# A change to a kernel

A Trainium2 kernel in raw Bass. Each change is traced through the code before it is run; then its result is given, and at the end why.

## The inputs

From the reference program:

~~~python
kernel_name = 'mk_prb_d1_jaxref_r4_b26716'
_drawn_inputs = setup_inputs
def setup_inputs(seed: int=0):
    np.random.seed(seed)
    _w = jnp.asarray
    def _L0_attn_setup():
        import jax, jax.numpy as jnp
        import numpy as np
        import math
        D_MODEL = 512
        NUM_HEADS = 16
        HEAD_DIM = D_MODEL // NUM_HEADS
        key = jax.random.key(seed)
        k_x, k_wqkv, k_bqkv, k_wo, k_bo = jax.random.split(key, 5)
        B, S = (2, 512)
        scale = 1.0 / math.sqrt(D_MODEL)
        return {'x': jax.random.normal(k_x, (B, S, D_MODEL), dtype=jnp.float32), 'w_qkv': jax.random.normal(k_wqkv, (3 * D_MODEL, D_MODEL), dtype=jnp.float32) * scale, 'b_qkv': jax.random.normal(k_bqkv, (3 * D_MODEL,), dtype=jnp.float32) * 0.01, 'w_out': jax.random.normal(k_wo, (D_MODEL, D_MODEL), dtype=jnp.float32) * scale, 'b_out': jax.random.normal(k_bo, (D_MODEL,), dtype=jnp.float32) * 0.01}
    _L0_attn_in = _L0_attn_setup()
    def _L0_ffn_setup():
        import jax, jax.numpy as jnp
        import numpy as np
        HIDDEN = 512
        INTER = 1408
        B, S = (2, 512)
        def _ternary(key, shape):
            return jax.random.randint(key, shape, -1, 2).astype(jnp.float32)
        key = jax.random.key(seed)
        ks = jax.random.split(key, 7)
        x = jax.random.normal(ks[0], (B, S, HIDDEN), dtype=jnp.float32)
        gate_w = _ternary(ks[1], (INTER, HIDDEN))
        up_w = _ternary(ks[2], (INTER, HIDDEN))
        down_w = _ternary(ks[3], (HIDDEN, INTER))
        gate_s = jax.random.uniform(ks[4], (INTER,), minval=0.01, maxval=0.1, dtype=jnp.float32)
        up_s = jax.random.uniform(ks[5], (INTER,), minval=0.01, maxval=0.1, dtype=jnp.float32)
        down_s = jax.random.uniform(ks[6], (HIDDEN,), minval=0.01, maxval=0.1, dtype=jnp.float32)
        return {'x': x, 'gate_w': gate_w, 'up_w': up_w, 'down_w': down_w, 'gate_s': gate_s, 'up_s': up_s, 'down_s': down_s}
    _L0_ffn_in = _L0_ffn_setup()
    _d = {'L0_attn_x': _L0_attn_in['x'], 'L0_attn_w_qkv': _L0_attn_in['w_qkv'], 'L0_attn_b_qkv': _L0_attn_in['b_qkv'], 'L0_attn_w_out': _L0_attn_in['w_out'], 'L0_attn_b_out': _L0_attn_in['b_out'], 'L0_ffn_gate_w': _L0_ffn_in['gate_w'], 'L0_ffn_up_w': _L0_ffn_in['up_w'], 'L0_ffn_down_w': _L0_ffn_in['down_w'], 'L0_ffn_gate_s': _L0_ffn_in['gate_s'], 'L0_ffn_up_s': _L0_ffn_in['up_s'], 'L0_ffn_down_s': _L0_ffn_in['down_s']}
    _x0 = _d['L0_attn_x']
    _d['L0_attn_x'] = jax.random.normal(jax.random.fold_in(jax.random.key(seed), 1), (16, 512, 512), dtype=_x0.dtype)
    del _x0
    return _d
def setup_inputs(seed=0):
    import zlib
    import numpy as np
    out = dict(_drawn_inputs(seed))
    spreads = {}
    factors = {'L0_attn_b_qkv': 8.0, 'L0_attn_b_out': 8.0}
    for name, (base, spread) in spreads.items():
        noise = np.random.default_rng([zlib.crc32(name.encode()), seed]).standard_normal(out[name].shape)
        drawn = base * np.exp(spread * noise) if base else spread * noise
        out[name] = jnp.asarray(drawn.astype(out[name].dtype))
    for name, factor in factors.items():
        out[name] = (out[name] * factor).astype(out[name].dtype)
    return out
~~~

## The kernel

This version passes the check below. Parts that the changes do not touch are left out, as marked.

~~~python
from contextlib import ExitStack
import math
import concourse.bass as bass
from concourse import mybir
F32 = mybir.dt.float32
F16 = mybir.dt.float16
I32 = mybir.dt.int32
ALU = mybir.AluOpType
ACT = mybir.ActivationFunctionType
AX = mybir.AxisListType.X
P = 128
B, S, D = 16, 512, 512
H, HD = 16, 32
FF = 1408
EPS = 1e-5
DC = D // P
TT = S // P
NT = FF // P
E3 = 3 * D
HG = P // HD
HC = HD + 2
OW = 2 * HC
HSHIFT = 2.0 ** -7
SUM_SHIFT = 2.0 ** -14
MASK = -2.0 ** 100
NOMAX = 2.0 ** 126
UNITS = [(kind, 2 * pair + e) for pair in range(2) for kind, e in
         (("U3", 0), ("U20", 0), ("U3", 1), ("U20", 1), ("U1", 0))]
NU = len(UNITS)
NCH = 2 * NU
# ... lines 31 to 37 stand in the diff
        return [(g, 3, 0)]
    if kind == "U20":
        return [(g, 0, 0), (g, 2, P)]
    return [(g, 1, 0), (g + 1, 1, 2 * P)]
def pieces(s):
    return [(jj, g, qt, jj * 512 + col) for jj in range(2) for g, qt, col in regions(s // 2)]
PIECES_UNTIL = [sum(len(pieces(i)) for i in range(s + 1)) for s in range(NCH)]
PLAN = [
    "v2*3 v3*3", "v0*3 v1*3", "q1*3 k1*3", "g0*2 u0*2 g1*2", "o0*3 o1*3", "o2*3 o3*3", "u1*2 g2*2 u2*2",
    "g3*2 u3*2 g4*2", "q2*3 k2*3", "u4*2 g5*2 u5*2", "g6*2 u6*2 g7*2", "u7*2 g8*2 u8*2", "q3*3 k3*3",
    "g9*2 u9*2 g10*2", "u10*2 d0*4", "d1*4 d0*2", "d1*2 d2*4", "d2*2 r0*3", "s0*3 d3*2", "d3*4",
]
PLAN_NONE = ["q0*3 k0*3 v2*3 v3*3 v0*3 v1*3 q1*3 k1*3 q2*3 k2*3 q3*3 k3*3"]
PLAN_FIRST = [
# ... lines 52 to 59 stand in the diff
def has(mode, kind):
    if kind in "obf":
        return mode != "first"
    if kind == "D":
        return mode == "tail"
    if kind in "rsyYxRnl":
        return mode in ("first", "mid")
    return mode != "tail"
TAIL_SLOTS = len(PLAN_TAIL)
def o_rank(mode, t):
    return TILE_ORDER.index(t) if mode == "tail" else t
BEFORE = {"first": "none", "mid": "mid", "last": "mid", "tail": "last"}
def lay_out(mode):
    items, seen, placed, ends = [], {}, {}, {}
    for s, text in enumerate(PLANS[mode]):
        parts = []
        for word in text.split():
            name, count = word.split("*")
            if has(mode, name[0]):
                parts += [(name[0], int(name[1:]))] * int(count)
        for i, item in enumerate(parts):
            place = s, min(i // 2, 2)
            if item not in seen:
                seen[item] = 0
                items.append(item)
            placed.setdefault(place, []).append((items.index(item), seen[item]))
            seen[item] += 1
            if seen[item] == PARTS[item[0]]:
                ends.setdefault(place, []).append(items.index(item))
    assert all(seen[kind, i] == PARTS[kind] for kind, i in items)
    return items, placed, ends
MODES = ("none", "first", "mid", "last", "tail")
ITEMS, PLACED, ENDS = ({m: lay_out(m)[i] for m in MODES} for i in range(3))
assert len(ITEMS["mid"]) % 3 == 0
BASE = {"none": -len(ITEMS["first"]) - len(ITEMS["none"]), "first": -len(ITEMS["first"]), "mid": 0, "last": 0,
        "tail": len(ITEMS["last"])}
def bank_of(mode, n):
    return 5 + (BASE[mode] + n) % 3
def bank_at(mode, kind, i):
    return bank_of(mode, ITEMS[mode].index((kind, i)))
DVE_MID = [
    "| | v2 |", "v3 | | |", "| v0 v1 | q1 |", "| k1 | g0 u0 |", "g1 | | o0 |", "o1 | | o2 |", "o3 | | u1 |",
    "g2 | u2 | g3 |", "u3 | g4 | q2 |", "| k2 | u4 |", "y0 g5 | | u5 g6 u6 | y1 y2 y3 Y0", "g7 | | u7 g8 |",
    "u8 | | q3 |", "| | k3 g9 u9 |", "| g10 | u10 |", "| | |", "d0 | | d1 |", "| | d2 |", "| r0 | s0 |", "| | d3 |",
]
DVE_FIRST = [
    "O0 h8 h9 | | j0 | j1", "h10 j2 | | S0 | j3 g0 h11", "j4 j5 u0 | | g1 F0 |", "| u1 | | g2 u2",
    "| | w0 w1 g3 | u3", "| w2 | y0 g4 | w3 u4 y1", "w4 | | g5 | u5 w5 y2 y3", "| | Y0 g6 | u6 w6", "| w7 | g7 u7 |",
    "| | g8 e0 u8 |", "| e1 | g9 | u9 e2", "| | F1 B0 |", "g10 u10 | C0 | |", "| | d0 |", "| | d1 |", "| | |",
    "| | d2 |", "| | |", "| r0 | |", "| s0 | d3 |",
]
ACT_MID = [
    "| | | v2 |", "v3 | | | v0 |", "v1 q1 | | | |", "k1 | | g0 | |", "u0 g1 | | | |", "| | | |", "| | | g2 u1 |",
    "| | u2 g3 | g4 |", "u3 | q2 | | k2 |", "| | | u4 g5 |", "| | g6 u5 | |", "u6 g7 | g8 | | u7 |",
    "| | q3 u8 | x0 |", "g9 k3 | x1 | | |", "u9 g10 | x2 x3 | | u10 |", "| | | |", "| | | |", "| | | |",
    "r0 | s0 | | |", "| | | |",
]
ACT_FIRST = [
    "h9 h10 h11 | | | |", "g0 | | | |", "g1 | | u0 | |", "| | g2 | | w0 u1 w1 g3", "u2 | w2 | | | g4",
    "u3 w3 | | w4 | | w5", "g5 u4 | | | g6 u5 | w6 w7", "| | | |", "u6 | g7 | | u7 |", "g8 | | | |",
    "g9 u8 | | | | x0 x1", "u9 | | g10 | | x2 x3", "u10 | | | |", "| | | |", "| | | |", "| | | |", "| | | |",
    "| | | r0 |", "| | | s0 |", "| | | |",
]
POOL_MID = [
    "| | b0 b1", "| | b2 b3", "| | f0 f1", "| | f2 f3", "u0 | |", "| |", "| | u1", "u2 | |", "u3 | |", "| | u4",
    "u5 | |", "u6 R0 n0 n1 | | u7", "n2 n3 | |", "u8 l0 | |", "u9 | u10 l1 |", "l2 l3 | |", "| |", "| |", "| |",
    "| |",
]
POOL_FIRST = [
# ... lines 129 to 140 stand in the diff
}
STEPS = dict(DVE=4, ACT=5, POOL=3)
def read_places(engine, mode):
    places = {}
    for s, text in enumerate(TABLES[mode][engine]):
        parts = text.split("|")
        assert len(parts) == STEPS[engine]
        for place, part in enumerate(parts):
            places[s, place] = [(w[0], int(w[1:])) for w in part.split() if has(mode, w[0])]
    return places
READ_PLACES = {(e, m): read_places(e, m) for e in STEPS for m in ("first", "mid", "last", "tail")}
V_COUNT = {2: 1, 3: 2, 0: 3, 1: 4}
PER = dict(
    qk_ready=2 * DC, qk_hi=2 * DC, qk_lo=2 * DC, v_ready=TT, v_hi=TT, v_lo=TT,
    s_ready=NU, s_max=PIECES_UNTIL[-1], exp_done=2 * NCH, p_hi=NCH, p_lo=NCH, pt0=16 * NCH, pt1=16 * NCH,
    pv_ready=NCH, o_sum=NCH, o_recip=NCH, o_norm=NCH, o_hi=NCH, o_lo=NCH, turned01=32, turned23=32,
    gate_ready=NT, up_ready=NT, tanh_done=NT, gated=NT, hidden=NT, h_hi=NT, h_lo=NT,
    down_ready=TT, ffn_scaled=TT, proj_ready=TT, out_added=TT, x_plus_bias=TT, x_plus_ffn=TT,
    res_loaded=16, out_stored=16 * TT, x_loaded=16, x_turned=16 * TT,
    ln_stats=TT, ln_moments=TT, ln_vareps=1, ln_rstd=1, ln_norm=TT, ln_hi=TT, ln_lo=TT,
)
def at(b, name, n):
    return b * PER[name] + n
QKV, GATE, UP, OUT, DOWN = range(5)
BLOCKS = [3 * DC, NT, NT, DC, NT]
WB = 512
LAG = 4
GROUPS, AT_BLOCK = [], {}
def lay_group(i, *blocks):
    GROUPS.append((i, len(AT_BLOCK), len(blocks)))
    for n in blocks:
        AT_BLOCK[i, n] = len(AT_BLOCK)
for n in range(0, 3 * DC, 2):
    lay_group(QKV, n, n + 1)
for n in range(0, NT, 2):
    for i in (GATE, UP):
        lay_group(i, *range(n, min(n + 2, NT)))
for n in range(0, DC, 2):
    lay_group(OUT, n, n + 1)
for n in range(0, NT, 2):
    lay_group(DOWN, *range(n, min(n + 2, NT)))
GROUPS_OF = [[n for n, g in enumerate(GROUPS) if g[0] == i] for i in range(5)]
OUTS_GROUPS = GROUPS_OF[OUT] + GROUPS_OF[DOWN]
MAX_COL = {QKV: 0, "hidden": 1, GATE: 2, UP: 3, OUT: 4, DOWN: 5, "bias": 6}
SMALLS = 3 * DC + 2 * NT
UNFLAGGED = 4
SUM_LO_CHUNKS = (2, 9)
def groups_until(*kinds):
    return max(max(GROUPS_OF[i]) for i in kinds) + 1
def ready_with(i, n):
    return max(k for k, (_, first, _) in enumerate(GROUPS) if first <= AT_BLOCK[i, n]) + 1
NONE_DVE = ("m0 m1 q0 m2 m3 k0 m4 m5 v2 m6 v3 m7 m8 v0 m9 m10 v1 m11 M0 q1 X0 k1 h0 h1 q2 h2 h3 k2 h4 h5 q3 h6 k3 "
            "h7").split()
NONE_ACT = "q0 k0 v2 v3 v0 t0 t1 v1 t2 t3 q1 t4 t5 k1 h0 h1 t6 q2 h2 h3 t7 k2 h4 h5 q3 h6 h7 k3 h8".split()
FFN_IN_MAX_ITEM = 8
def block_program(nc, x, w_qkv, gate, up, w_out, down, smalls, b_out, down_s, out):
    with ExitStack() as ctx:
        def sb(name, shape, dt=F32):
            return ctx.enter_context(nc.sbuf_tensor(name, shape, dt))
        n_weights = 2 * WB * len(AT_BLOCK)
        n_h = 2 * NT * S
        memory = sb("memory", [P, n_weights + n_h], F16)
        qk = sb("qk", [P, DC, 2, 2, S], F16)
        vv = sb("vv", [P, TT, H, OW], F16)
        p32 = sb("p32", [P, 2, CW])
# ... lines 206 to 208 left out
        region_a = sb("region_a", [P, 2 * TT * D], F16)
        region_b = sb("region_b", [P, TT, D])
        ffn_out = sb("ffn_out", [P, TT, D])
        o_hl = sb("o_hl", [P, DC, TT, 2, P], F16)
# ... lines 213 to 226 left out
        identity = sb("identity", [P, P])
        ones = sb("ones", [P, P])
# ... lines 229 to 238 left out
        stats = sb("stats", [P, TT, 6])
        moments = sb("moments", [P, TT, 2])
        vareps = sb("vareps", [P, TT])
        minus_half = sb("minus_half", [P, TT])
        rstd = sb("rstd", [P, TT])
        ps = ctx.enter_context(nc.psum_tensor("ps", [P, 8, 512], F32))
        o_t = region_a[:, :].rearrange("p (c t w n) -> p c t w n", c=DC, t=TT, w=2)
        x_hl = region_a[:, :].rearrange("p (t w n) -> p t w n", w=2, t=TT)
        x_in = res = region_b
        h_all = memory[:, n_weights:].rearrange("p (i w n) -> p i w n", i=NT, w=2)
        bv_hl = ffn_out[:, 0:2, :].rearrange("p t n -> p (t n)").bitcast(F16)[:, 0:2 * DC * P]\
            .rearrange("p (w c n) -> p w c n", w=2, c=DC)
        def h_t(w, f, toks=slice(0, S)):
            return h_all[:, NT - 1 - f, w, toks]
        def area(offset, n):
            return memory[:, offset:offset + n]
        def part_of(w, first_block, n):
            return area(2 * WB * first_block, 2 * WB * n).rearrange("p (j w n) -> p j w n", w=2, n=WB)[:, :, w, :]
        def float32_of(first_block, n):
            return area(2 * WB * (first_block + LAG), 2 * WB * n).bitcast(F32)
        turned_max = ps[0:2, 4, 0:P]
        spread_two = ps[:, 4, P:P + 2]
        summed_lo = ps[0:1, 4, 510:512]
        def weight(i, w, n, col, width):
            start = 2 * WB * AT_BLOCK[i, n] + WB * w + col
            return memory[:, start:start + width]
        def o_slot(i, n):
            return ps[:, 4, i * OW:i * OW + n]
        def o_halves(n):
            return ps[:, 4, 0:n * OW].rearrange("p (s two c) -> p s c two", two=2, c=HC)[:, :, 0:HD + 1, :]
        def o_sums(n):
            return ps[:, 4, 4 * OW:4 * OW + n * (HD + 1)].rearrange("p (s c) -> p s c", c=HD + 1)
        def o_dst(s, w):
            kind, g = UNITS[s // 2]
            cols = slice(2 * HD * (s % 2), 2 * HD * (s % 2) + 2 * HD)
            if kind == "U3":
                return o_hl[:, g, 2:3, w, cols].rearrange("p t (j d) -> p j t d", d=HD)
            if kind == "U20":
                return o_hl[:, g, 0:2, w, cols].rearrange("p t (j d) -> p j t d", d=HD)
            return o_hl[:, g:g + 2, 3, w, cols].rearrange("p e (j d) -> p j e d", d=HD)
        def o_src(s):
            n = len(pieces(s))
            return o32[:, s % 2, 0:n, :].rearrange("p (j e) d -> p j e d", j=2)
        sem = {n: ctx.enter_context(nc.semaphore(n)) for n in PER}
        weights_loaded = [ctx.enter_context(nc.semaphore(f"weights_loaded{i}")) for i in range(5)]
        qkv_loaded = [ctx.enter_context(nc.semaphore(f"qkv_loaded{k}")) for k in range(3)]
        smalls_loaded = ctx.enter_context(nc.semaphore("smalls_loaded"))
        gate_loaded_last = ctx.enter_context(nc.semaphore("gate_loaded_last"))
        up_loaded_last = ctx.enter_context(nc.semaphore("up_loaded_last"))
        qkv_max = ctx.enter_context(nc.semaphore("qkv_max"))
        ffn_in_max = ctx.enter_context(nc.semaphore("ffn_in_max"))
        outs_sums = ctx.enter_context(nc.semaphore("outs_sums"))
        max_found = ctx.enter_context(nc.semaphore("max_found"))
        qkv_batch = ctx.enter_context(nc.semaphore("qkv_batch"))
        ffn_in_batch = ctx.enter_context(nc.semaphore("ffn_in_batch"))
        outs_batch = ctx.enter_context(nc.semaphore("outs_batch"))
        max_turned = ctx.enter_context(nc.semaphore("max_turned"))
        scaling = ctx.enter_context(nc.semaphore("scaling"))
        two_spread = ctx.enter_context(nc.semaphore("two_spread"))
        lo_summed = ctx.enter_context(nc.semaphore("lo_summed"))
        qkv_scaled = ctx.enter_context(nc.semaphore("qkv_scaled"))
        ffn_in_scaled = ctx.enter_context(nc.semaphore("ffn_in_scaled"))
        outs_scaled = ctx.enter_context(nc.semaphore("outs_scaled"))
        w_hi_done = ctx.enter_context(nc.semaphore("w_hi_done"))
        w_lo_done = ctx.enter_context(nc.semaphore("w_lo_done"))
        ffn_lo_parts = ctx.enter_context(nc.semaphore("ffn_lo_parts"))
        ffn_lo_found = ctx.enter_context(nc.semaphore("ffn_lo_found"))
        down_lo_parts = ctx.enter_context(nc.semaphore("down_lo_parts"))
        down_lo_found = ctx.enter_context(nc.semaphore("down_lo_found"))
        flags_done = ctx.enter_context(nc.semaphore("flags_done"))
        consts_done = ctx.enter_context(nc.semaphore("consts_done"))
        bv_split = ctx.enter_context(nc.semaphore("bv_split"))
        bias_ready = ctx.enter_context(nc.semaphore("bias_ready"))
        bias_folded = ctx.enter_context(nc.semaphore("bias_folded"))
        wait_over = {e: ctx.enter_context(nc.semaphore(f"wait_over_{e}")) for e in ("dve", "pool", "sp")}
        block = ctx.enter_context(nc.Block())
        N_CONSTS = 9
        N_QKV_SCALED = 6
        N_FFN_IN_SCALED = 4
        def bank_user(mode, n):
            if n >= 3:
                return ITEMS[mode][n - 3], 0
            if mode == "none":
                return None, 0
            return ITEMS[BEFORE[mode]][n - 3], int(mode != "first")
        def row_of(b, kind):
            return b - 1 if kind in "oD" else b + 1 if kind in "rs" else b
        def qk_count(kind, t):
            return 2 * t + (kind in "ks") + 1
        @block.sync
        def _(sp):
            sp.dma_start(x_in[:, :, :], x[0].rearrange("(t p) n -> p t n", p=P)).then_inc(sem["x_loaded"], 16)
            def load_run(dst, src, done):
                sp.dma_start(dst, src).then_inc(done, 16)
            sp.dma_start(smalls_in[:, :], smalls).then_inc(smalls_loaded, 16)
            for k in range(3):
                load_run(float32_of(AT_BLOCK[QKV, DC * k], DC), w_qkv[:, k * DC * WB:(k + 1) * DC * WB], qkv_loaded[k])
            def turned_pairs(i):
                return memory[:, 2 * WB * (AT_BLOCK[GATE, 0] + LAG):2 * WB * (AT_BLOCK[GATE, 0] + LAG + 2 * (NT - 1))]\
                    .bitcast(F32).rearrange("p (n two m) -> p n two m", two=2, m=2 * WB)[:, :, int(i == UP), :]
            def load_turned(i, src, done, done_last):
                load_run(turned_pairs(i), src[:, 0:(NT - 1) * WB].rearrange("p (n m) -> p n m", m=2 * WB), done)
                load_run(float32_of(AT_BLOCK[i, NT - 1], 1), src[:, (NT - 1) * WB:NT * WB], done_last)
            def turn_x(b):
                for t in range(TT):
                    sp.wait_ge(sem["ln_lo"], at(b, "ln_lo", t + 1)).then_inc(wait_over["sp"], 1)
                    sp.dma_start_transpose(
                        x_t[:, :, :, t * P:(t + 1) * P].rearrange("p w c n -> p (w c) n"),
                        x_hl[:, t, :, :].rearrange("p w n -> p (w n)")).then_inc(sem["x_turned"], 16)
            turn_x(0)
            load_turned(GATE, gate, weights_loaded[GATE], gate_loaded_last)
            load_turned(UP, up, weights_loaded[UP], up_loaded_last)
            load_run(float32_of(AT_BLOCK[OUT, 0], DC), w_out, weights_loaded[OUT])
            load_run(float32_of(AT_BLOCK[DOWN, 0], NT), down, weights_loaded[DOWN])
            for dst, src in [(bout_bc[:, :], b_out.partition_broadcast(P)),
                             (downs_bc[:, :], down_s.partition_broadcast(P))]:
                sp.dma_start(dst, src, allow_slow_non_contiguous=True).then_inc(smalls_loaded, 16)
            def turn_o(c, name):
                sp.dma_start_transpose(o_t[:, c, :, :, :].rearrange("p t w n -> p (t w) n"),
                                       o_hl[:, c, :, :, :].rearrange("p t w n -> p (t w n)"))\
                  .then_inc(sem[name], 16)
            def turn_o_tiles(tiles):
                for c in (2, 3):
                    sp.dma_start_transpose(o_t[:, c, tiles, :, :].rearrange("p t w n -> p (t w) n"),
                                           o_hl[:, c, tiles, :, :].rearrange("p t w n -> p (t w n)"))\
                      .then_inc(sem["turned23"], 16)
            def period(b, mode):
                cur, prev, nxt = mode != "tail", mode != "first", mode in ("first", "mid")
                for s in range(NCH if cur else TAIL_SLOTS):
                    if s == 0 and not prev:
                        sp.wait_ge(sem["ln_lo"], at(b, "ln_lo", TT))
                        sp.dma_start(x_in[:, :, :], x[b + 1].rearrange("(t p) n -> p t n", p=P))\
                          .then_inc(sem["x_loaded"], 16)
                    if s == 0 and prev and cur:
                        sp.wait_ge(sem["ln_lo"], at(b, "ln_lo", TT))
                        sp.dma_start(res[:, :, :], x[b - 1].rearrange("(t p) n -> p t n", p=P))\
                          .then_inc(sem["res_loaded"], 16)
                    if s in (0, 1) and not cur:
                        sp.wait_ge(sem["o_lo"], at(b - 1, "o_lo", NCH - 2 + 2 * s)).then_inc(wait_over["sp"], 1)
                        turn_o_tiles((slice(0, TT - 1), slice(TT - 1, TT))[s])
                    if s == 2 and prev and cur:
                        sp.wait_ge(sem["o_lo"], at(b - 1, "o_lo", NCH)).then_inc(wait_over["sp"], 1)
                        turn_o(2, "turned23")
                        turn_o(3, "turned23")
                    if s in ((5, 6) if cur else (1, 2)) and prev:
                        half = s - (5 if cur else 1)
                        for n in range(2 * half, 2 * half + 2):
                            t = n if cur else TILE_ORDER[n]
                            sp.wait_ge(sem["out_added"], at(b - 1, "out_added", n + 1))
                            sp.dma_start(out[b - 1].rearrange("(t p) n -> p t n", p=P)[:, t, :], res[:, t, :])\
                              .then_inc(sem["out_stored"], 16)
                    if s == 8 and cur and prev and not nxt:
                        sp.wait_ge(sem["out_stored"], at(b - 1, "out_stored", 16 * TT))
                        sp.dma_start(res[:, :, :], x[b].rearrange("(t p) n -> p t n", p=P))\
                          .then_inc(sem["res_loaded"], 16)
                    if s == 8 and nxt and prev:
                        sp.wait_ge(sem["out_stored"], at(b - 1, "out_stored", 16 * TT))
                        sp.dma_start(x_in[:, :, :], x[b + 1].rearrange("(t p) n -> p t n", p=P))\
                          .then_inc(sem["x_loaded"], 16)
                    if s == (15 if prev else 13) and nxt:
                        sp.wait_ge(sem["up_ready"], at(b, "up_ready", NT)).then_inc(wait_over["sp"], 1)
                        turn_x(b + 1)
                    if s == 18 and cur:
                        if nxt:
                            sp.wait_ge(sem["x_turned"], at(b + 1, "x_turned", 16 * TT)).then_inc(wait_over["sp"], 1)
                        else:
                            sp.wait_ge(sem["proj_ready"], at(b - 1, "proj_ready", TT)).then_inc(wait_over["sp"], 1)
                        sp.wait_ge(sem["o_lo"], at(b, "o_lo", NCH // 2)).then_inc(wait_over["sp"], 1)
                        turn_o(0, "turned01")
                        turn_o(1, "turned01")
                    if cur:
                        i, name = s % 2, f"pt{s % 2}"
                        if s >= 2:
                            sp.wait_ge(sem["pv_ready"], at(b, "pv_ready", s - 1)).then_inc(wait_over["sp"], 1)
                        elif prev:
                            sp.wait_ge(sem["pv_ready"], at(b - 1, "pv_ready", NCH + s - 1))\
                              .then_inc(wait_over["sp"], 1)
                        sp.wait_ge(sem["p_hi"], at(b, "p_hi", s + 1)).then_inc(wait_over["sp"], 1)
                        sp.dma_start_transpose(p_t[:, i, 0, :, :], phl[:, i, 0, :]).then_inc(sem[name], 16)
                        sp.wait_ge(sem["p_lo"], at(b, "p_lo", s + 1)).then_inc(wait_over["sp"], 1)
                        sp.dma_start_transpose(p_t[:, i, 1, :, :], phl[:, i, 1, :]).then_inc(sem[name], 16)
            period(0, "first")
            with nc.Fori(1, B - 1, engines=type(mybir.ALL_ENGINES)([sp.engine]), hint_back_edge=True) as b:
                period(b, "mid")
            period(B - 1, "last")
            period(B, "tail")
            sp.wait_ge(sem["out_stored"], B * PER["out_stored"])
        @block.tensor
        def _(pe):
            def mm(o, l, r, start, stop):
                return nc.tensor.matmul(o, lhsT=l, rhs=r, start=start, stop=stop, skip_group_check=True)
            has_lo = {}
            def qk_part(bank, kind, t, k):
                a, v = [(0, 0), (1, 0), (0, 1)][k]
                block = DC if kind in "ks" else 0
                for c in range(DC):
                    last = mm(ps[:, bank, :], weight(QKV, a, block + c, t * P, P), x_t[:, v, c, :],
                              k == 0 and c == 0, k == 2 and c == DC - 1)
                if k == 2:
                    last.then_inc(sem["qk_ready"], 1)
            def v_part(bank, t, k):
                a, v = [(0, 0), (1, 0), (0, 1)][k]
                for c in range(DC):
                    last = mm(ps[:, bank, :], x_t[:, v, c, t * P:(t + 1) * P], weight(QKV, a, 2 * DC + c, 0, D),
                              k == 0 and c == 0, k == 2 and c == DC - 1)
                if k == 2:
                    last.then_inc(sem["v_ready"], 1)
            def ffn_part(bank, i, f, k, name, flagged):
# ... lines 447 to 459 left out
            def down_part(b, bank, t, k):
                toks = slice(t * P, (t + 1) * P)
                w, tiles = [(0, range(0, 4)), (0, range(4, 8)), (1, range(0, 4)), (1, range(4, 8)),
# ... lines 463 to 467 left out
                for i in tiles:
# ... lines 469 to 485 left out
                if user is None:
                    return
                kind, i = user
                r, m = row_of(b - ago, kind), BEFORE[mode] if ago else mode
                if kind == "v":
                    pe.wait_ge(sem["v_lo"], at(r, "v_lo", V_COUNT[i]))
                elif kind == "g":
                    pe.wait_ge(sem["gated"], at(r, "gated", i + 1))
                elif kind == "u":
                    pe.wait_ge(sem["hidden"], at(r, "hidden", i + 1))
                elif kind == "o":
                    pe.wait_ge(sem["out_added"], at(r, "out_added", o_rank(m, i) + 1))
                elif kind in "dD":
                    pe.wait_ge(sem["ffn_scaled"], at(r, "ffn_scaled", i + 1))
                else:
                    pe.wait_ge(sem["qk_lo"], at(r, "qk_lo", qk_count(kind, i)))
            def scores(b, mode, u):
                kind, g = UNITS[u]
                last_group = regions(u)[-1][0]
                pe.wait_ge(sem["qk_lo"], at(b, "qk_lo", 2 * last_group + 2))
                if u:
                    pe.wait_ge(sem["s_max"], at(b, "s_max", PIECES_UNTIL[2 * u - 1]))
                elif mode != "first":
                    pe.wait_ge(sem["s_max"], at(b - 1, "s_max", PIECES_UNTIL[-1]))
                for group, qt, col in regions(u):
                    w = (qt + 1) * P
                    for n, (a, v) in enumerate([(0, 0), (1, 0), (0, 1)]):
                        for j in range(HG):
                            rows = slice(j * HD, (j + 1) * HD)
                            last = mm(ps[:, j, col:col + w], qk[rows, group, 0, a, qt * P:(qt + 1) * P],
                                      qk[rows, group, 1, v, 0:w], n == 0, n == 2)
                last.then_inc(sem["s_ready"], 1)
            def values(r, s):
                if s == 0:
                    pe.wait_ge(sem["v_lo"], at(r, "v_lo", TT))
                    if isinstance(r, int) and r == 0:
                        pe.wait_ge(outs_scaled, 3)
                if s:
                    pe.wait_ge(sem["o_norm"], at(r, "o_norm", s))
                elif not (isinstance(r, int) and r == 0):
                    pe.wait_ge(sem["o_norm"], at(r - 1, "o_norm", NCH))
                if isinstance(r, int) and r == 0 and s in SUM_LO_CHUNKS:
                    sum_lo(SUM_LO_CHUNKS.index(s))
                pe.wait_ge(sem[f"pt{s % 2}"], at(r, f"pt{s % 2}", 32 * (s // 2 + 1)))
                for i, (jj, g, qt, col) in enumerate(pieces(s)):
                    h = HG * g + 2 * (s % 2) + jj
                    for kt in range(qt + 1):
                        j = col // P + kt
                        mm(o_slot(i, OW), p_t[:, s % 2, 0, j, :], vv[:, kt, h, :], kt == 0, False)
                        last = mm(o_slot(i, HC), p_t[:, s % 2, 1, j, :], vv[:, kt, h, 0:HC], False, kt == qt)
                last.then_inc(sem["pv_ready"], 1)
            def turn_max(nth):
                pe.wait_ge((qkv_batch, ffn_in_batch, outs_batch)[nth], (1, 2, 2)[nth])
                nc.tensor.matmul(turned_max, lhsT=amax[:, 2 * nth:2 * nth + 2], rhs=identity[:, :], start=True,
                                 stop=True, skip_group_check=True).then_inc(max_turned, 1)
            def spread(nth):
                pe.wait_ge(scaling, 4 * nth + 4)
                nc.tensor.matmul(spread_two, lhsT=ones[0:2, :], rhs=diagonal[:, nth, :], start=True, stop=True,
                                 skip_group_check=True).then_inc(two_spread, 1)
            def sum_lo(col):
                pe.wait_ge((ffn_lo_found, down_lo_found)[col], 1)
                nc.tensor.matmul(summed_lo[:, col:col + 1], lhsT=lo_max[:, col:col + 1], rhs=ones[:, 0:1], start=True,
                                 stop=True, skip_group_check=True).then_inc(lo_summed, 1)
            def read_flag(col):
                pe.wait_ge(flags_done, col + 1)
# ... lines 551 to 557 stand in the diff
            pe.wait_ge(sem["x_turned"], at(0, "x_turned", 16 * TT))
            for n, (kind, i) in enumerate(ITEMS["none"]):
                if n == FFN_IN_MAX_ITEM:
                    turn_max(1)
                pe.wait_ge(w_lo_done, ready_with(QKV, DC * "qkv".index(kind) + DC - 1))
                bank_free(0, "none", n)
                for k in range(3):
                    if kind == "v":
                        v_part(bank_of("none", n), i, k)
                    else:
                        qk_part(bank_of("none", n), kind, i, k)
                    if n == FFN_IN_MAX_ITEM and k == 1:
                        spread(1)
            def period(b, mode):
                cur, prev, nxt = mode != "tail", mode != "first", mode in ("first", "mid")
                def fill(s, place):
                    for n, k in PLACED[mode].get((s, place), []):
                        kind, i = ITEMS[mode][n]
                        bank = bank_of(mode, n)
                        if mode == "first" and k == 0 and kind in "gu":
                            pe.wait_ge(w_lo_done, ready_with(UP if kind == "u" else GATE, i))
                        if mode == "first" and k == 0 and (kind, i) == ("g", UNFLAGGED):
                            has_lo["gate, up"] = read_flag(0)
                        if k == 0:
                            bank_free(b, mode, n)
                        if mode == "first" and k == 0 and (kind, i) == ("d", 0):
                            pe.wait_ge(w_lo_done, groups_until(DOWN))
                            has_lo["down"] = read_flag(1)
                            pe.wait_ge(bv_split, 2 * DC)
                            for j, (a, v) in enumerate([(0, 0), (1, 0), (0, 1)]):
                                for c in range(DC):
                                    last = mm(ps[:, bank, :], bv_hl[:, a, c, :], weight(OUT, v, c, 0, D),
                                              j == 0 and c == 0, j == 2 and c == DC - 1)
                            last.then_inc(bias_ready, 1)
                            pe.wait_ge(bias_folded, 1)
                        if kind == "v":
                            v_part(bank, i, k)
                        elif kind in "qkrs":
                            if kind == "r" and k == 0:
                                pe.wait_ge(sem["x_turned"], at(b + 1, "x_turned", 16 * TT))
                            qk_part(bank, kind, i, k)
                        elif kind == "g":
                            ffn_part(bank, GATE, i, k, "gate_ready", mode != "first" or i >= UNFLAGGED)
                        elif kind == "u":
                            ffn_part(bank, UP, i, k, "up_ready", mode != "first" or i >= UNFLAGGED)
                        elif kind == "d":
                            down_part(b, bank, i, k)
                        elif kind == "D":
                            down_part(b - 1, bank, i, k)
                        else:
                            if i == 0 and k == 0:
                                pe.wait_ge(sem["turned01"], at(b - 1, "turned01", 32))
                                pe.wait_ge(sem["turned23"], at(b - 1, "turned23", 32))
                            elif i == 1 and k == 0 and not cur:
                                pe.wait_ge(sem["turned23"], at(b - 1, "turned23", 64))
                            project(bank, i, k)
                for s in range(NCH if cur else TAIL_SLOTS):
                    if cur and s % 2 == 0:
                        scores(b, mode, s // 2)
                    if mode == "first" and s == 1:
                        turn_max(2)
                    fill(s, 0)
                    fill(s, 1)
                    if mode == "first" and s == 1:
                        spread(2)
                    if s >= LAG_V and cur:
                        values(b, s - LAG_V)
                    elif s < LAG_V and prev:
                        values(b - 1, NCH + s - LAG_V)
                    fill(s, 2)
            period(0, "first")
            with nc.Fori(1, B - 1, engines=type(mybir.ALL_ENGINES)([pe.engine]), hint_back_edge=True) as b:
                period(b, "mid")
            period(B - 1, "last")
            period(B, "tail")
        @block.scalar
        def _(act):
            def ln_hi(b, t):
                act.wait_ge(sem["ln_norm"], at(b, "ln_norm", t + 1))
                nc.scalar.copy(x_hl[:, t, 0, :], x_in[:, t, :]).then_inc(sem["ln_hi"], 1)
            def split_hi(n):
                i, block, count = GROUPS[n]
                if n >= 2:
                    act.wait_ge(w_lo_done, n - 1)
                nc.scalar.activation(part_of(0, block, count),
                                     float32_of(block, count).rearrange("p (j n) -> p j n", n=WB), ACT.Copy,
                                     scale=inv[:, MAX_COL[i]:MAX_COL[i] + 1]).then_inc(w_hi_done, 1)
            def qk_hi(r, bank, kind, t):
                act.wait_ge(sem["qk_ready"], at(r, "qk_ready", qk_count(kind, t)))
                tile = t + (DC if kind in "ks" else 0)
                nc.scalar.activation(qk[:, t, int(kind in "ks"), 0, :], ps[:, bank, :], ACT.Identity,
                                     bias=bqkv[:, tile:tile + 1]).then_inc(sem["qk_hi"], 1)
            def v_hi(b, bank, t):
                act.wait_ge(sem["v_ready"], at(b, "v_ready", V_COUNT[t]))
                if t < 2 and not (isinstance(b, int) and b == 0):
                    act.wait_ge(sem["pv_ready"], at(b - 1, "pv_ready", NCH))
                nc.scalar.copy(vv[:, t, :, 0:HD], ps[:, bank, :].rearrange("p (h d) -> p h d", h=H))\
                    .then_inc(sem["v_hi"], 1)
            for t in range(TT):
                ln_hi(0, t)
            def junk(k):
                return region_a[:, k % 2 * 2 * WB:(k % 2 + 1) * 2 * WB]
            def sum_out(nth):
                n = OUTS_GROUPS[nth]
                i, block, count = GROUPS[n]
                act.wait_ge(weights_loaded[i], 16)
                if nth >= 2:
                    act.wait_ge(outs_sums, nth - 1)
                nc.scalar.activation(junk(nth)[:, 0:count * WB].rearrange("p (j n) -> p j n", n=WB),
                                     float32_of(block, count).rearrange("p (j n) -> p j n", n=WB), ACT.Abs,
                                     accum_out=group_max[:, n:n + 1]).then_inc(outs_sums, 1)
            def split_ffn_in(n):
                if n == 0:
                    act.wait_ge(ffn_in_scaled, N_FFN_IN_SCALED)
                split_hi(groups_until(QKV) + n)
            act.wait_ge(qkv_scaled, 1)
            for n in GROUPS_OF[QKV]:
                split_hi(n)
            act.wait_ge(qkv_scaled, N_QKV_SCALED)
            for token in NONE_ACT:
                kind, i = token[0], int(token[1:])
                if kind == "v":
                    v_hi(0, bank_at("none", kind, i), i)
# ... lines 681 to 686 left out
            def period(b, mode):
# ... lines 688 to 736 left out
                def o_hi(r, s):
# ... lines 738 to 740 left out
                    if s == NCH // 2 and r is b and prev:
                        act.wait_ge(sem["turned23"], at(b - 1, "turned23", 32))
# ... lines 743 to 765 left out
        def _(dve):
# ... lines 767 to 775 left out
            def power_of_two(nth, done, shift=1.0):
                cols = slice(2 * nth, 2 * nth + 2)
                peak, power = top[:, nth:nth + 1], top_two[:, nth:nth + 1]
                dve.wait_ge(max_turned, nth + 1)
                v.tensor_reduce(peak, turned_max, AX, ALU.max).then_inc(scaling, 1)
# ... lines 781 to 786 left out
                v.tensor_scalar(diagonal[:, nth, :], identity[0:2, 0:2], power, None, ALU.mult).then_inc(scaling, 1)
                dve.wait_ge(two_spread, nth + 1)
                v.reciprocal(inv[:, cols], spread_two).then_inc(done, 2)
                v.tensor_copy(two[:, cols], spread_two).then_inc(done, 1)
                dve.wait_ge(done, 3)
# ... lines 792 to 866 left out
            def ln_variance(b):
                for t in range(TT):
                    dve.wait_ge(sem["ln_stats"], at(b, "ln_stats", t + 1)).then_inc(wait_over["dve"], 1)
                    v.bn_aggr(moments[:, t, :], stats[:, t, :]).then_inc(sem["ln_moments"], 1)
                dve.wait_ge(sem["ln_moments"], at(b, "ln_moments", TT))
# ... lines 872 to 882 left out
            for t in range(TT):
# ... lines 884 to 886 left out
            for t in range(TT):
# ... lines 888 to 1035 left out
        def _(pool):
# ... lines 1037 to 1046 left out
            g.memset(ones[:, :], 1.0).then_inc(consts_done, 1)
            g.memset(identity[:, :], 1.0).then_inc(consts_done, 1)
            for n, sign in enumerate((1, -1)):
                pool.wait_ge(consts_done, 7 + n)
                g.affine_select(out=identity[:, :], in_=identity[:, :], compare_op=ALU.is_ge, fill=0.0, base=0,
# ... lines 1052 to 1064 left out
            for t in range(TT):
# ... lines 1066 to 1143 left out
~~~

## The check

Each version is built for the chip and then run in the instruction-level simulator with its race detector on. The run must end, and the outputs must be finite and agree with the reference within bounds. A version can fail by a data race, a semaphore race, a deadlock, NaN or inf, wrong values, a read of memory that it has not written, or a refusal by the build. The simulator fills memory that was never written with NaN and refuses most reads of bytes that still belong to an earlier tile.

## Change 1, to the kernel above

~~~diff
--- before.py
+++ after.py
@@ -31,7 +31,7 @@
 CW = 1024
 CB = CW // P
 LAG_V = 2
-PE_PAD = 6
+PE_PAD = 38
 def regions(unit):
     kind, g = UNITS[unit]
     if kind == "U3":
@@ -52,8 +52,8 @@
     "", "g0*2 u0*2", "g1*2 u1*2", "g2*2 u2*2", "g3*2 u3*2", "g4*2 u4*2", "g5*2 u5*2", "g6*2 u6*2", "g7*2 u7*2",
     "g8*2 u8*2", "g9*2 u9*2", "g10*2 u10*2", "d0*4", "d0*2 d1*2", "d1*4", "d2*4", "d2*2", "r0*3", "s0*3 d3*2", "d3*4",
 ]
-PLAN_LAST = PLAN[:16] + ["d1*2 d2*2", "d2*2", "d2*2", ""]
-PLAN_TAIL = ["D3*6", "o0*3 o2*3", "o3*3 o1*3"]
+PLAN_LAST = PLAN[:14] + ["u10*2 d0*2", "d0*2", "d0*2", "d1*2", "d1*2", "d1*2"]
+PLAN_TAIL = ["D2*6 D3*1", "D3*5 o0*3", "o2*3 o3*3 o1*3"]
 PLANS = {"none": PLAN_NONE, "first": PLAN_FIRST, "mid": PLAN, "last": PLAN_LAST, "tail": PLAN_TAIL}
 PARTS = dict(v=3, q=3, k=3, r=3, s=3, g=2, u=2, o=3, d=6, D=6)
 TILE_ORDER = [0, 2, 3, 1]
@@ -129,12 +129,12 @@
     "| |", "| |", "u0 | |", "u1 | |", "u2 | |", "u3 | |", "u4 | |", "u5 R0 n0 | |", "u6 n1 | |", "u7 | | n2",
     "u8 | | n3", "u9 | |", "u10 | l0 | l1 l2 l3", "| |", "| |", "| |", "| |", "| |", "| |", "| |",
 ]
-DVE_LAST = [text.replace("d3", "") for text in DVE_MID]
+DVE_LAST = DVE_MID[:16] + ["| | |", "d0 | | |", "| | |", "| | | d1"]
 POOL_LAST = list(POOL_MID)
 POOL_LAST[10:14] = [text + f" c{t}" for t, text in enumerate(POOL_MID[10:14])]
-DVE_TAIL = ["| | | D3", "| | o0 | o2", "o3 o1 | | |"]
+DVE_TAIL = ["| | | D2", "| | | D3", "o0 o2 o3 o1 | | |"]
 ACT_TAIL = ["| | | |"] * 3
-POOL_TAIL = ["f0 f1 f2 | | f3", "| |", "| |"]
+POOL_TAIL = ["f0 f1 | | f2", "| | f3", "| |"]
 TABLES = {
     "first": dict(DVE=DVE_FIRST, ACT=ACT_FIRST, POOL=POOL_FIRST), "mid": dict(DVE=DVE_MID, ACT=ACT_MID, POOL=POOL_MID),
     "last": dict(DVE=DVE_LAST, ACT=ACT_MID, POOL=POOL_LAST), "tail": dict(DVE=DVE_TAIL, ACT=ACT_TAIL, POOL=POOL_TAIL),
@@ -551,7 +551,7 @@
                 return pe.value_load(lo_flag[0:1, col:col + 1].bitcast(I32))
             pe.wait_ge(consts_done, N_CONSTS)
             for _ in range(PE_PAD):
-                nc.tensor.matmul(turned_max, lhsT=ones[:, 0:2], rhs=identity[:, :], start=True, stop=True,
+                nc.tensor.matmul(turned_max[:, 0:2], lhsT=ones[:, 0:2], rhs=identity[:, 0:2], start=True, stop=True,
                                  skip_group_check=True)
             turn_max(0)
             spread(0)
~~~

### Trace

1. Diff in order.
- `PE_PAD` goes from 6 to 38; it counts the opening matmuls on PE.
- `PLAN_LAST` keeps `PLAN[:14]`, spreads d0 and d1 over slots 14 to 19, and drops d2. `PLAN_TAIL` becomes D2, D3, o0, o2, o3, o1. This touches banks 5 to 7, `down_ready`, `ffn_scaled` and `proj_ready`.
- `DVE_LAST` reads d0 at slot 17 place 0 and d1 at slot 19 place 3.
- `DVE_TAIL` reads D2 in slot 0, D3 in slot 1, and all four o tiles at slot 2 place 0.
- `POOL_TAIL` moves f2 to slot 0 place 2 and f3 to slot 1 place 2.
- The padding matmul narrows to `turned_max[:, 0:2]` with `identity[:, 0:2]`, in bank 4.

2. Layout counts. Slot 14 `u10*2 d0*2` gives u10 place 0 and d0 place 1; slots 15 and 16 give d0 two more parts each, so d0 has 6. Slots 17 to 19 give d1 6. In the tail, D2 has 6, D3 has 1+5, and each o has 3, so `seen == PARTS` holds. `PLAN_LAST` has 14+6 = 20 slots and `DVE_LAST` has 16+4 = 20, equal to NCH. The tail tables have 3 entries each, equal to `TAIL_SLOTS`.

3. Does the changed length break bank rotation? ITEMS["last"] holds 4 v, 6 q/k, 22 g/u, 4 o, d0 and d1: 38 items. The mid list has 42, still a multiple of 3. u10 is item 35 (bank 5+35%3 = 7), d0 is 36 (bank 5), d1 is 37 (bank 6). `BASE["tail"]` is 38, so D2 takes bank 7, D3 bank 5, o0 bank 6, o2 bank 7, o3 bank 5, o1 bank 6. `bank_user` gives, through `ITEMS[...][n - 3]`, u10, d0, d1, D2, D3, o0. Each previous user has the same bank, so the rotation is continuous although 38 is no multiple of 3.

4. Are the reuse waits for the right counts? With b = 16 in the tail, the first three have ago 1 and row 15. D2 waits `hidden` at u10, count 11; D3 waits `ffn_scaled` 1; o0 waits `ffn_scaled` 2. o2 has user D2 with ago 0, and `row_of` maps D to row 15, `ffn_scaled` 3. o3 waits 4. o1 waits `out_added` at `o_rank("tail", 0) + 1` = 1. DVE scales in the order d0, d1, D2, D3, so these counts match the tiles. A matmul starting in a bank follows its reader's completion, which is the bank guard the Trainium skill's PSUM page asks for. No collision appears.

5. Accumulation groups: D3 part 0 runs in tail slot 0 and its other parts in slot 1. Values(19) comes between, but writes bank 4. D2 in bank 7 has finished. D3 is alone in bank 5, so no other start flag clears its bits. In the last block, d0 stretches over scores for units 8 and 9, which write banks up to 3. It keeps its bits too.

6. Does a DVE read block something PE needs for d0 or d1? PE completes d0 at slot 16 place 0, before values(14); DVE reads it in slot 17. PE completes d1 at slot 19 place 0, before values(17); DVE reads it at slot 19 place 3. PE banks in the last block need only users u9 for d0 and g10 for d1, whose reads stand in slots 13 and 14. No cycle there.

7. Tail slot 0: PE does D2 parts 0 to 3, values(18), D2 parts 4 and 5, then D3 part 0. DVE takes D2 at place 3. The old tail had D3 with the same six parts in the same slot, read at the same place, so values(18) still precedes that read. D3 part 0's bank needs only `ffn_scaled` 1, already made in slot 17.

8. Tail slot 1: PE runs D3 parts 1 to 4, values(19), D3 part 5, then o0. DVE waits for D3 at place 3. Can values(19) need an `o_norm` that DVE gives only after place 3? The old table read o2 at this same place, and old PE finished o2 (`o2` parts in place 2) after values(19). So that dependency already resolved before place 3. o0 is later than D3 on PE, so its transpose waits do not hold D3.

9. Pool f3 now waits at slot 1 place 2 for `ffn_scaled` 4. D3 depends on hidden data and on values(19), not on Pool output after that place as far as printed. The handler body is left out. The slot 0 relation is the old f3/D3 one shifted by a slot. f2 takes the old f3 place, with D2 the old D3 place.

10. Tail slot 2: PE runs o2, o3, o1. DVE runs o0, o2, o3, o1 at place 0, matching PE's `proj_ready` order and `TILE_ORDER`. o1 needs `turned23` 64, hence `o_lo` 20. If chunk 19 were normalised after DVE's place 0 this would be a cycle; old DVE_TAIL also read o1 at slot 2 place 0 under the same wait, so that normalisation precedes it. o1 also needs `out_added` 1; o0 comes first on DVE and needs f0, which Pool places in slot 0. SP turns both tile groups before its `out_added` waits in slot 1, so SP adds no loop.

11. Data lifetime: D2 now reads tile 2 of the hidden values in the tail, as D3 read tile 3. No tail item writes `h_all`, and weights stay. `ffn_out[:, 2]` is written later than before; its old reader f2 stands at slot 3 of the last block. Its new reader f2 stands in the tail, after `ffn_scaled` 3 in the plan; the exact waits are left out. `x_plus_bias` placement (c0 to c3) is unchanged.

12. Padding: K is 128, M is 2, N is 2, output `ps[0:2, 4, 0:2]`, fp32, both operands SBUF, guarded by `consts_done` 9. `turn_max(0)` rewrites all 128 columns with start=True before it raises `max_turned`, on which DVE waits; narrower padding leaves no unwritten column. PE matmuls complete in order by the Trainium skill's TensorE page. Thirty-eight matmuls signal nothing, so no count moves.

13. Weighing: the riskiest new access is D3's matmul into bank 5 after d0, closed by the `ffn_scaled` wait in `bank_free`; next is the D3 read on DVE behind values(19), closed by the old o2 read at the same place. Remaining doubt lies in the unprinted handlers for D and f, and in whatever uses `ENDS`. The forecast is that it passes.

Verdict before the run: it passes the check (chance of passing: 90 in 100).

### Result

The version failed with a semaphore race.

~~~text
SemaphoreRace: SP (I-553) increments semaphore 120:turned23 from 512 to 528 and is not ordered after PE (I-4717)'s wait for it >= 512, which can be met by SP (I-550) (incremented it to 496), SP (I-551) (incremented it to 512) and also by SP (I-551) (incremented it to 512) and this update: on hardware the wait may pass after either.
~~~

## Trying a fix

The message names SP raising `turned23` from 512 to 528 against PE's wait for 512. With `turned23=32`, that wait is the tail's `at(15, "turned23", 32)`, made before o0. SP's tail slot 0 raises 480 to 512; slot 1's first transpose raises it to 528 after `o_lo` 20. The old plan waited before `values(b - 1, 19)`, so `pv_ready` ordered that transpose after the wait. `PLAN_TAIL` entry `"D3*5 o0*3"` puts o0 at parts 5 to 7, place 2, after those values. Nothing then orders 528 after either the wait or the counted increments. A repair can supply one order. SP waiting for 512 before slot 1's transposes keeps the new plan; asking o0 for 64 would hold it until chunk 19 is turned.

~~~diff
--- before.py
+++ after.py
@@ -375,4 +375,6 @@
                           .then_inc(sem["res_loaded"], 16)
                     if s in (0, 1) and not cur:
+                        if s == 1:
+                            sp.wait_ge(sem["turned23"], at(b - 1, "turned23", 32)).then_inc(wait_over["sp"], 1)
                         sp.wait_ge(sem["o_lo"], at(b - 1, "o_lo", NCH - 2 + 2 * s)).then_inc(wait_over["sp"], 1)
                         turn_o_tiles((slice(0, TT - 1), slice(TT - 1, TT))[s])
~~~

The new SP wait needs only slot 0's two transposes, already issued, so it adds no cycle. The increments to 528 and 544 now follow every increment that PE's 512 counts, and o1 still waits for 544. No count of `turned23` changes; `wait_over["sp"]` gains one, and no printed line waits on it. The remaining risk is a second fault of the moved d and D tiles in unprinted handlers, hidden by this first one. Chance of passing: 82 in 100.

The patched version passed the check.

The patched version passed the check; it was not run on a chip. The run confirms that SP's wait for 512 cures the fault: slot 1's transposes now start after all that PE's wait counts. The wait gives up the overlap of slot 0's transposes with slot 1's, and keeps the new plan whole. The cause's chain from `pv_ready` to `o_lo` rests partly on left-out lines, a likely reading not marked as such.

## Why change 1 failed

The rule is in the Trainium skill's page on DMA: two DMAs in flight on one semaphore can fill each other's count. An increment that a wait does not count is safe when it comes after the wait or after the increments that the wait did count. Before the change the place of o0, ahead of chunk 19's values, gave the first order.

On hardware slot 1's early increments could stand in for missing ones of either of slot 0's transposes, letting PE read `o_t` chunk 2 or 3 stale. A chip could be harmed, though the timing likely makes it rare (not run).

The trace in hindsight. Step 10 visited the right lines and stopped at deadlock: "SP turns both tile groups before its `out_added` waits in slot 1, so SP adds no loop." It never asked whether the second pair's increments could meet the first pair's wait. Step 8 had already recorded the decisive order: "values(19), D3 part 5, then o0". The printed code supplied the rest: `turn_o_tiles` used one semaphore in both slots, with nothing on SP between them that waited for slot 0's transposes to finish. Comparing with the old `"o0*3 o2*3"` would have shown that the wait used to stand before values(19).

The bank users and part counts in steps 2 to 7 recount correctly. One detail of step 5 is false, without effect on the outcome: d0's parts end in slot 16, so of the two named units only unit 8's scores fall inside d0, while unit 9's, in slot 18, fall inside d1; both write banks 0 to 3 only. Step 13's claim that the remaining doubt lay in unprinted handlers and in `ENDS` was false, since the fault stood in printed PE and SP lines.

To carry over. When a plan change moves a consumer's wait past an instruction that releases a later DMA on the same semaphore, recompute the wait's absolute value and check that the later increment still cannot start until the wait has passed, or until every increment that the wait counts has landed.
